# A change to a kernel

A Trainium2 kernel in raw Bass. Each change is traced through the code before it is run; then its result is given, and at the end why.

## The inputs

From the reference program:

~~~python
kernel_name = 'mk_decoder_preln_d1_seqx_r2_945b1c'
~~~

The reference program's inputs, by name, type and shape:

~~~text
x: float32 [4, 1024, 512]
ctx_1024: float32 [4, 64, 512]
mask_Bx1xSxS2_ik1: int32 [4, 1, 1024, 64]
L0_attn_W_qkv: float32 [512, 1536]
L0_attn_W_out: float32 [512, 512]
L0_attn_b_out: float32 [512]
L0_xattn_Wq: float32 [512, 512]
L0_xattn_bq: float32 [512]
L0_xattn_Wk: float32 [512, 512]
L0_xattn_bk: float32 [512]
L0_xattn_Wv: float32 [512, 512]
L0_xattn_bv: float32 [512]
L0_xattn_Wo: float32 [512, 512]
L0_ffn_w1: float32 [512, 2048]
L0_ffn_b1: float32 [2048]
L0_ffn_w2: float32 [2048, 512]
L0_ffn_b2: float32 [512]
~~~

## The kernel

This version passes the check below. Parts that the changes do not touch are left out, as marked.

~~~python
import concourse.bass as bass
from concourse import mybir
from contextlib import ExitStack
P = 128
BATCH, SEQ, E = 4, 1024, 512
EC = E // P
TILE = 512
NB = TILE // P
TILES = BATCH * SEQ // TILE
TILES_PER_BATCH = SEQ // TILE
KEYS = 64
HEADS, HEAD_DIM = 16, 32
PAIRS = HEADS // 2
HEADS_PER_CHUNK = P // HEAD_DIM
# ... lines 15 to 23 left out
SQUARE = 32
LINE = 128
VALUE_BANK = (5, 6, 7, 0)
SELF_BANK = (4, 3)
PROB_BANK = 5
KEY_BANK = (7, 5)
SCORE_BANK = (4, 5, 6, 7, 1, 2, 3, 4)
# ... lines 31 to 36 stand in the diff
LAST_PROJ_BANK = (0, 1, 2, 7)
FIRST_BANK = (0, 1, 5, 3)
def decoder_layer_program(nc, x, ctxT, mask, wqkvT, woutT, b_out, xwqT, bq, xwkT, bk, xwvT, bv, xwoT,
                          w1, b1, w2, b2, out):
    fp32, fp32r, i32 = mybir.dt.float32, mybir.dt.float32r, mybir.dt.int32
    ALU, ACT, AX = mybir.AluOpType, mybir.ActivationFunctionType, mybir.AxisListType
# ... lines 43 to 48 left out
    def cols(n, width=P):
        return slice(n * width, (n + 1) * width)
# ... lines 51 to 53 left out
    keys_dram = nc.dram_tensor("keys_dram", (BATCH, P, EC * KEYS), fp32).ap()
    values_dram = nc.dram_tensor("values_dram", (BATCH, P, E), fp32).ap()
    whole = ExitStack()
    with whole:
# ... lines 58 to 65 left out
        def at(hl, *index):
            return tuple(part[(slice(None),) + index] for part in hl)
        sb, pair, sem = names(whole)
        bank = [whole.enter_context(nc.psum_tensor(f"bank{i}", [P, TILE], fp32)) for i in range(8)]
# ... lines 70 to 72 left out
        zT_parts = sb("zT", [P, 2, EC, TILE], fp32r)
        zT = zT_parts[:, 0, :, :], zT_parts[:, 1, :, :]
# ... lines 75 to 79 left out
        mv1, mv2, mv3 = sb("mv1", [P, NB, 2]), sb("mv2", [P, NB, 2]), sb("mv3", [P, NB, 2])
# ... lines 81 to 92 left out
        ln1, ln2, ln3 = (tuple(sem(f"{n}_{what}") for what in ("stats", "mv", "ve", "rstd", "ready"))
                         for n in ("ln1", "ln2", "ln3"))
        z1_ready, z2_ready, z3_ready = ln1[4], ln2[4], ln3[4]
# ... lines 96 to 121 left out
        def transposed_rows(pe, ready, t, i, to_bank, done):
            pe.wait_ge(ready, NB * t + i + 1)
            for c in range(EC):
                last = pe.transpose(bank[to_bank][:, cols(c)], zn[:, i, cols(c)], ident[:, :])
            last.then_inc(done, 1)
        def transpose_high(act, i, from_bank, done, made, t):
            act.wait_ge(done, NB * t + i + 1)
            act.activation(zT[0][:, :, cols(i)], chunks(bank[from_bank][:, :]), ACT.Copy).then_inc(made, 1)
        def transpose_low(dve, i, from_bank, hi_made, made, t):
            dve.wait_ge(hi_made, NB * t + i + 1)
            dve.tensor_tensor(zT[1][:, :, cols(i)], chunks(bank[from_bank][:, :]), f(zT[0][:, :, cols(i)]),
                              ALU.subtract).then_inc(made, 1)
        def transposed_chunks(pe, t, first_bank):
            pe.wait_ge(z1_ready, NB * (t + 1))
            for c in range(EC):
                for i in range(NB):
                    last = pe.transpose(bank[first_bank + c][:, cols(i)], zn[:, i, cols(c)], ident[:, :])
                last.then_inc(z1T_done, 1)
        def chunk_high(act, t, c, first_bank):
            act.wait_ge(z1T_done, EC * t + c + 1)
            act.activation(zT[0][:, c, :], bank[first_bank + c][:, :], ACT.Copy).then_inc(z1T_hi, 1)
        def chunk_low(dve, t, c, first_bank):
            dve.wait_ge(z1T_hi, EC * t + c + 1)
            dve.tensor_tensor(zT[1][:, c, :], bank[first_bank + c][:, :], f(zT[0][:, c, :]), ALU.subtract
                              ).then_inc(z1T_lo, 1)
        def load_ff_weights(sp, c):
            s = c % STAGES
            sp.dma_start(w1_raw[:, s, :, :], w1[:, cols(c)].rearrange("(c p) n -> p c n", p=P)
                         ).then_inc(w1_loaded[s], 16)
            sp.dma_start(w2_raw[:, s, :], w2[cols(c), :]).then_inc(w2_loaded[s], 16)
        def w1_chunk(c, *k):
            return tuple(w1_parts[(slice(None), c, s) + k] for s in range(2))
        def w1_high(act, c):
            act.wait_ge(w1_loaded[c % STAGES], 16 * (c // STAGES + 1))
            act.activation(w1_chunk(c)[0], w1_raw[:, c % STAGES, :, :], ACT.Copy).then_inc(w1_hi, 1)
# ... lines 157 to 168 left out
        def squares(n, to):
            row, col = divmod(n, QUADS)
            taken = zn[cols(row, SQUARE), :, :].rearrange("p i (c q f) -> p i c q f", c=EC, q=QUADS)
            put = to[cols(col, SQUARE), :, :].rearrange("p c (i q t) -> p i c q t", i=NB, q=QUADS)
            return put[:, :, :, row, :], taken[:, :, :, col, :]
        layer = ExitStack()
        with layer:
# ... lines 176 to 179 left out
            wqk = weight_views(0)
# ... lines 181 to 185 left out
            kb_hi, kb_lo = pair("kb", [P, PAIRS, P])
            vb = pair("vb", [P, PAIRS, P])
# ... lines 188 to 195 left out
            values_done, values_added = sem("values_done"), sem("values_added")
# ... lines 197 to 217 left out
            def stats_ahead(dve, n, blocks):
# ... lines 219 to 221 left out
                for i in blocks:
                    dve.bn_stats(stats1[:, i, :], ahead[i]).then_inc(ln1[0], 1)
            def aggregate(dve, n, mv, ln):
                dve.wait_ge(ln1[0], NB * (n + 1))
                dve.nop(nofuse=True)
                for i in range(NB):
                    dve.bn_aggr(mv[:, i, :], stats1[:, i, :]).then_inc(ln[1], 1)
            def next_stats(dve, t, blocks):
# ... lines 230 to 232 left out
                for i in blocks:
                    dve.bn_stats(stats1[:, i, :], x_in[:, i, :]).then_inc(ln1[0], 1)
            setup = ExitStack()
            with setup:
# ... lines 237 to 248 left out
                for c in range(EC):
                    CHUNKS += [wqkvT[2 * E + c * P:2 * E + (c + 1) * P, :], woutT[cols(c), :]]
                CHUNKS += [w[cols(c), :] for w in (xwvT, xwkT, xwqT, xwoT) for c in range(EC)]
# ... lines 252 to 254 left out
                TARGET = [at(part, n % PARTS) for n in range(SETUP_ONLY)]
                TARGET += [at(w, c) for w in (wk, wq, wo) for c in range(EC)]
                with nc.Block() as block:
# ... lines 258 to 275 left out
                    def _(act):
                        def split_high(n):
# ... lines 278 to 280 left out
                            elif PARTS <= n < SETUP_ONLY:
                                act.wait_ge(part_used, (n - PARTS) // 2 + (1 if n < WVO_CHUNK + 2 * EC else 0))
                            act.activation(TARGET[n][0], raw(n), ACT.Copy).then_inc(split_hi, 1)
                        def evacuate_high(hl, banks, done, made):
                            act.wait_ge(done, 1)
                            for m in range(EC):
                                act.activation(hl[0][:, m, :], bank[banks + m][:, :], ACT.Copy).then_inc(made, 1)
# ... lines 288 to 290 left out
                        for d in range(2):
                            act.activation(ctx2[0][:, :, :, d, :], ctx_raw[:, :, :, :], ACT.Copy
# ... lines 293 to 295 left out
                        evacuate_high(wqk, 0, wqk_done, wqk_hi)
# ... lines 297 to 306 left out
                    def _(dve):
# ... lines 308 to 325 left out
                        dve.wait_ge(ln1[0], NB)
                        for i in range(NB):
                            dve.bn_aggr(mv1[:, i, :], stats1[:, i, :]).then_inc(ln1[1], 1)
                        for n in range(12, 16):
                            split_low(n)
                        norm_rows(dve, lambda i: x_in[:, i, :], mv1, rstd1, ln1, 0)
                        evacuate_low(wqk, 0, wqk_hi, wqk_lo)
# ... lines 333 to 342 left out
                    def _(pool):
                        for blocks in (kb_lo[:, 0:EC, :], kb_lo[:, EC:PAIRS, :], *(part_[:, :, :] for part_ in (kb_hi, *vb))):
# ... lines 345 to 353 left out
                        norm_rstd(pool, mv1, ve1, rstd1, ln1, 0)
                        pool.wait_ge(shaped, 2)
                    @block.tensor
                    def _(pe):
                        def fold(first_chunk, banks, done):
                            for c in range(EC):
                                n = first_chunk + 2 * c
                                pe.wait_ge(split_hi, n + 2)
                                for m in range(EC):
                                    pe.matmul(bank[banks + m][:, :], part[0][:, n % PARTS, cols(m)],
                                              part[0][:, (n + 1) % PARTS, :], start=c == 0, stop=False)
                                pe.wait_ge(split_lo, n + 2)
                                for m in range(EC):
                                    pe.matmul(bank[banks + m][:, :], part[1][:, n % PARTS, cols(m)],
                                              part[0][:, (n + 1) % PARTS, :], start=False, stop=False)
                                    last = pe.matmul(bank[banks + m][:, :], part[0][:, n % PARTS, cols(m)],
                                                     part[1][:, (n + 1) % PARTS, :], start=False, stop=c == EC - 1)
                                last.then_inc(part_used if c < EC - 1 else done, 1)
                        def value_share(b, c):
                            return product(pe, bank[b][:, :], at(ctx2, c, b),
                                           at(part, (VALUES_CHUNK + c) % PARTS), c == 0, c == EC - 1)
# ... lines 375 to 395 left out
            with both:
                sb, pair, sem = names(both)
                yv = pair("yv", [P, EC, TILE])
                HALVES = cols(0, P // 2), cols(1, P // 2)
                act_in = sb("act_in", [P, 3, TILE])
                keysT = act_in[:, 0:2, :].rearrange("p s (b c k) -> p (s b) c k", b=BATCH // 2, c=EC)
# ... lines 402 to 410 left out
                y_done, s1_done, v_done, pT_done, pv_done = (
                    sem("y_done"), sem("s1_done"), sem("v_done"), sem("pT_done"), sem("pv_done"))
                q_done, s2_done, o_done = sem("q_done"), sem("s2_done"), sem("o_done")
                y_hi, v_hi, pT_hi, q_hi, o_hi = sem("y_hi"), sem("v_hi"), sem("pT_hi"), sem("q_hi"), sem("o_hi")
                y_lo, v_lo, pT_lo, q_lo, o_lo = sem("y_lo"), sem("v_lo"), sem("pT_lo"), sem("q_lo"), sem("o_lo")
                s1_large, s1_masked, s1_max, s1_bias, s1_exp, s1_den, s1_rden, prob_ready = (
                    sem("s1_large"), sem("s1_masked"), sem("s1_max"), sem("s1_bias"), sem("s1_exp"), sem("s1_den"),
                    sem("s1_rden"), sem("prob_ready"))
                s2_masked, attn_full, attn_lo = sem("s2_masked"), sem("attn_full"), sem("attn_lo")
                keys_done, keys_out, keys_stored = sem("keys_done"), sem("keys_out"), sem("keys_stored")
                kv_loaded, kv_hi, kv_ready = sem("kv_loaded"), sem("kv_hi"), sem("kv_ready")
                x_biased, x1_ready = sem("x_biased"), sem("x1_ready")
                BLOCKS, SECOND = [], []
                for h in range(HEADS_PER_CHUNK):
                    r = cols(h, HEAD_DIM)
                    own, other, low = (
                        part_[cols(at_rows, HEAD_DIM), :, :].rearrange("p (m o) n -> p m o n", o=2)
                        [:, :, h // 2, cols(h % 2, KEYS)]
                        for part_, at_rows in ((kb_hi, h), (kb_hi, (h + 2) % HEADS_PER_CHUNK), (kb_lo, h)))
                    BLOCKS.append(((own, low), keys_now[r, :, :]))
                    SECOND.append((other, keys_now[r, :, :]))
                for h in range(HEADS_PER_CHUNK):
                    r = cols(h % 2, KEYS)
                    BLOCKS.append((
                        tuple(v[r, :, :].rearrange("p (m o) n -> p m o n", o=2)[:, :, h // 2, cols(h, HEAD_DIM)]
# ... lines 436 to 440 left out
                def key_chunk(m):
                    return bank[KEY_BANK[m // 2]][:, cols(m % 2, BATCH * KEYS)]
                def pipeline(engine, step, last_step, peeled=0):
                    step(0, None, 0)
                    step(1, 0, 1)
                    with engine.Fori(0, (TILES - 2 - peeled) // 2) as n:
                        for u in range(2):
                            step(2 * n + u + 2, 2 * n + u + 1, u)
                    for t in range(TILES - peeled, TILES):
                        step(t, t - 1, t % 2)
# ... lines 451 to 456 stand in the diff
                    return not (isinstance(a, int) and a >= TILES - 2)
                with nc.Block() as block:
                    @block.sync
                    def _(sp):
                        def load_mask(t):
                            for d in range(2):
                                sp.dma_start(mask_i[d * KEYS:(d + 1) * KEYS, :], mask[t, :, :]
                                             ).then_inc(mask_loaded, 16)
                        def load_kv(t):
                            batch = t // TILES_PER_BATCH
                            sp.dma_start(keys_now[:, :, :].rearrange("p c k -> p (c k)"), keys_dram[batch, :, :]
# ... lines 468 to 471 left out
                        for b in range(BATCH):
                            sp.wait_ge(values_added, b + 1)
                            sp.dma_start(values_dram[b, :, :], values[b]).then_inc(values_stored, 16)
                        sp.dma_start(b2_row[:, :], b2.partition_broadcast(P)).then_inc(b_loaded, 16)
                        def step(a, b, par):
                            if b is not None:
                                sp.wait_ge(kv_ready, len(BLOCKS) * (b + 1))
                                load_kv(b + 1)
                            if more(a):
                                sp.wait_ge(z1_turned, NB * (a + 1))
                                if first(a):
# ... lines 483 to 485 left out
                                for r in range(QUADS):
                                    for q in range(QUADS):
                                        sp.dma_start(
                                            z1_cols[cols(q, SQUARE), :, :].rearrange(
                                                "f c (r n) -> f c r n", r=QUADS)[:, :, r, :],
                                            raws[cols(r, SQUARE), 0:NB, :].rearrange(
                                                "f c (q n) -> f c q n", q=QUADS)[:, :, q, :]
                                            ).then_inc(z1_moved, 16)
                            if twice_more(a):
                                sp.wait_ge(z1_moved, MOVES * (a + 1))
                                load_ahead(sp, a + 2)
# ... lines 497 to 502 stand in the diff
                                    sp.dma_start(x_in[:, i, :], x2_dram[i, :, :]).then_inc(x_loaded[i], 16)
                            else:
                                for i in range(NB):
                                    sp.wait_ge(x1_ready, NB * a + i + 1)
                                    load_x(sp, a + 1, i)
# ... lines 508 to 516 stand in the diff
                        def store_x2(b, slot):
                            for i in range(NB):
                                sp.wait_ge(x2_ready, NB * b + i + 1)
                                sp.dma_start(x2_dram[b * NB + i, :, :], resid[:, slot, i, :]
                                             ).then_inc(x2_stored[i], 16)
                        def last_step(b):
                            for c in range(STAGES):
# ... lines 524 to 526 left out
                    def _(pool):
                        def silu_low(b, j):
                            pool.wait_ge(attn_full, PAIRS * b + j + 1)
                            pool.tensor_tensor(attn[1][:, j % 4, :], act_in[:, j % 3, :], f(attn[0][:, j % 4, :]),
                                               ALU.subtract).then_inc(attn_lo, 1)
                        def step(a, b, par):
                            if first(a):
# ... lines 534 to 539 stand in the diff
                                pool.wait_ge(x_loaded[i], 16 * (a + 1))
                                pool.tensor_tensor(x_in[:, i, :], x_in[:, i, :], bout_row[:, :], ALU.add
                                                   ).then_inc(x_biased, 1)
                            if b is not None:
# ... lines 544 to 549 stand in the diff
                            norm_rstd(pool, mv2, ve2, rstd2, ln2, a)
                            if twice_more(a):
                                norm_rstd(pool, mv1, ve1, rstd1, ln1, a + 2)
                        def last_step(b):
                            norm_rstd(pool, mv3, ve3, rstd3, ln3, 0)
                            for j in range(PAIRS):
                                silu_low(b, j)
                        pipeline(pool, step, last_step, peeled=2)
                    @block.scalar
# ... lines 559 to 565 stand in the diff
                        def o_high(b, m, banks=OUT_BANK):
                            act.wait_ge(o_done, EC * b + m + 1)
                            act.activation(qo[0][:, m, :], bank[banks[m]][:, :], ACT.Copy).then_inc(o_hi, 1)
                        def silu(b, j):
                            act.wait_ge(s2_masked, PAIRS * b + j + 1)
                            act.activation(attn[0][:, j % 4, :], act_in[:, j % 3, :], ACT.Silu)
                            act.activation(act_in[:, j % 3, :], act_in[:, j % 3, :], ACT.Silu
                                           ).then_inc(attn_full, 1)
                        def keys_high(b):
                            act.wait_ge(kv_loaded, 32 * (b + 1))
                            for hi, source in SECOND + [(hi, source) for (hi, _), source in BLOCKS]:
                                act.activation(hi, source, ACT.Copy).then_inc(kv_hi, 1)
# ... lines 578 to 587 left out
                        def z1_high(c):
                            act.activation(by_blocks(zT[0], c), by_quads(c), ACT.Copy).then_inc(z1T_hi, 1)
                        def step(a, b, par):
                            if b is not None:
# ... lines 592 to 594 left out
                                if not first(b):
# ... lines 596 to 599 left out
                                if not first(b):
                                    for c in range(1, EC):
                                        z1_high(c)
                                for j in range(4):
                                    silu(b, j)
                            if b is not None and first(b):
                                y_high(a, EC - 1)
# ... lines 607 to 618 stand in the diff
                                o_high(b, 1)
                                silu(b, 4)
# ... lines 621 to 627 stand in the diff
                                silu(b, 6)
                                v_high(a, 2)
                                v_high(a, 3)
                                silu(b, 7)
# ... lines 632 to 637 stand in the diff
                                        act.wait_ge(keys_done, m // 2 + 1)
                                    act.activation(keysT[:, :, m, :], key_chunk(m).rearrange(
                                        "p (b k) -> p b k", b=BATCH), ACT.Identity, bias=bk_col[:, m:m + 1]
                                        ).then_inc(keys_out, 1)
                            if first(a):
                                y_high(1, 0)
                                y_high(1, 1)
                                for i in range(NB):
                                    act.wait_ge(z2T_done, i + 1)
                                    act.activation(attn[0][:, :, cols(i)], chunks(bank[FIRST_Z2_BANK[i]][:, :]),
                                                   ACT.Copy).then_inc(z2T_hi, 1)
# ... lines 649 to 678 left out
                    @block.vector
                    def _(dve):
                        def low(hl, m, from_bank, hi_made, made, value):
                            dve.wait_ge(hi_made, value)
                            dve.tensor_tensor(hl[1][:, m, :], bank[from_bank][:, :], f(hl[0][:, m, :]),
                                              ALU.subtract).then_inc(made, 1)
# ... lines 685 to 691 stand in the diff
                                dve.wait_ge(values_done, b + 1)
                                dve.tensor_tensor(values[b], bank[b][:, :], bv_row[:, :], ALU.add
                                                  ).then_inc(values_added, 1)
                        def o_low(b, m, banks=OUT_BANK):
                            low(qo, m, banks[m], o_hi, o_lo, EC * b + m + 1)
                        def q_low(b, m):
# ... lines 698 to 702 left out
                        def mask_scores(b, j, banks=SCORE_BANK):
                            dve.wait_ge(s2_done, PAIRS * b + j + 1)
                            if j >= 3:
                                dve.wait_ge(attn_lo, PAIRS * b + j - 2)
                            dve.scalar_tensor_tensor(act_in[:, j % 3, :], bank[banks[j]][:, :], CROSS_SCALE,
                                                     mask_f[:, :], ALU.mult, ALU.mult).then_inc(s2_masked, 1)
                        def x1_rows(i, par):
                            return resid[:, par, i, :]
                        def start_step(b):
                            dve.wait_ge(kv_hi, len(SECOND + BLOCKS) * b + len(SECOND) + HEADS_PER_CHUNK)
                            for (hi, lo), source in BLOCKS[:HEADS_PER_CHUNK]:
                                dve.tensor_tensor(lo, source, f(hi), ALU.subtract).then_inc(kv_ready, 1)
                        def z1_low(a, c):
                            dve.wait_ge(z1T_hi, EC * a + c + 1)
                            dve.tensor_tensor(by_blocks(zT[1], c), by_quads(c), f(by_blocks(zT[0], c)), ALU.subtract
                                              ).then_inc(z1T_lo, 1)
                        def rows_ahead(n, b):
                            if b is not None:
                                dve.wait_ge(z2T_done, NB * (b + 1))
                            norm_rows(dve, lambda i: ahead[i], mv1, rstd1, ln1, n)
                            dve.wait_ge(z1_ready, NB * (n + 1))
                            dve.nop(nofuse=True)
                        def turn(a, blocks):
                            if more(a):
                                for i in blocks:
                                    dve.transpose(turned[:, :, i, :], zn[:, i, :].rearrange(
                                        "p (b f) -> p b f", f=SQUARE)).then_inc(z1_turned, 1)
# ... lines 730 to 733 left out
                        def values_low(b):
                            dve.wait_ge(kv_hi, len(SECOND + BLOCKS) * (b + 1))
                            for (hi, lo), source in BLOCKS[HEADS_PER_CHUNK:]:
                                dve.tensor_tensor(lo, source, f(hi), ALU.subtract).then_inc(kv_ready, 1)
                        def step(a, b, par):
                            if b is not None:
                                if first(b):
                                    rows_ahead(a + 1, b)
                                    mask_now(b)
                                start_step(b)
                                if more(a) and not first(b):
                                    rows_ahead(a + 1, b)
                                q_low(b, 0)
                                q_low(b, 1)
                                if not first(b):
                                    mask_now(b)
                                q_low(b, 2)
                                if not first(b):
                                    z1_low(a, 0)
                                q_low(b, EC - 1)
# ... lines 754 to 763 stand in the diff
                                add_values()
                                stats_ahead(dve, 1, range(NB))
                            if b is not None:
                                turn(a, range(2, NB))
                            if b is not None and first(b):
                                y_low(a, EC - 1)
# ... lines 770 to 787 stand in the diff
                                                  ).then_inc(s1_masked, 1)
                            dve.wait_ge(s1_masked, NB * (a + 1))
                            dve.reduce_max(nmax[:, :], prob[:, :, :], AX.X, negate=True).then_inc(s1_max, 1)
# ... lines 791 to 798 stand in the diff
                            dve.reciprocal(rden[:, :], den[:, :]).then_inc(s1_rden, 1)
                            dve.wait_ge(s1_rden, a + 1)
                            for i in range(NB):
                                dve.tensor_scalar(prob[:, i, :], prob[:, i, :], rden[:, i:i + 1], None, ALU.mult
                                                  ).then_inc(prob_ready, 1)
                            if b is not None:
                                for i in range(2):
                                    v_low(a, i)
                                    o_low(b, i)
# ... lines 808 to 815 stand in the diff
                            if b is not None:
                                mask_scores(b, 7)
# ... lines 818 to 825 stand in the diff
                                if b is not None and not first(b):
# ... lines 827 to 832 stand in the diff
                                if b is not None and i in (1, 2):
                                    o_low(b, i + 1)
                                dve.bn_stats(stats[:, i, :], x1_rows(i, par)).then_inc(ln2[0], 1)
                            dve.wait_ge(ln2[0], NB * (a + 1))
                            dve.nop(nofuse=True)
                            for i in range(NB):
# ... lines 839 to 841 left out
                            elif not more(a):
                                next_stats(dve, TILES, (0, 1))
                            norm_rows(dve, lambda i: x1_rows(i, par), mv2, rstd2, ln2, a)
                            if b is not None:
                                second_residual(dve, b, 0, 1 - par)
                                second_residual(dve, b, 1, 1 - par)
                            if b is not None:
                                second_residual(dve, b, 2, 1 - par)
                            if first(a):
                                y_low(1, 0)
                                y_low(1, 1)
                                for i in range(NB):
                                    dve.wait_ge(z2T_hi, i + 1)
                                    dve.tensor_tensor(attn[1][:, :, cols(i)], chunks(bank[FIRST_Z2_BANK[i]][:, :]),
                                                      f(attn[0][:, :, cols(i)]), ALU.subtract).then_inc(z2T_lo, 1)
# ... lines 857 to 860 left out
                            if twice_more(a):
                                stats_ahead(dve, a + 2, (2, 3))
                                aggregate(dve, a + 2, mv1, ln1)
                            elif not more(a):
                                next_stats(dve, TILES, (2, 3))
                            if b is not None:
                                second_residual(dve, b, 3, 1 - par)
                        def last_step(b):
                            aggregate(dve, TILES, mv3, ln3)
# ... lines 870 to 873 left out
                            values_low(b)
# ... lines 875 to 895 left out
                            o_low(b, 3, LAST_OUT_BANK)
                            transpose_low(dve, 3, FIRST_BANK[3], z3T_hi, z3T_lo, 0)
                        pipeline(dve, step, last_step, peeled=2)
                    @block.tensor
                    def _(pe):
                        def project(to_bank, lhs, rhs, done):
# ... lines 902 to 909 stand in the diff
                            for n in range(2):
                                j = 2 * m + n
                                pe.matmul(bank[banks[j]][:, :], kb_lo[:, j, :], qo[n][:, m, :],
                                          start=True, stop=False)
                                pe.matmul(bank[banks[j]][:, :], kb_hi[:, j, :], qo[n][:, m, :],
                                          start=False, stop=True).then_inc(s2_done, 1)
                        def cross_output(b, m, banks=OUT_BANK):
                            pe.wait_ge(attn_lo, PAIRS * b + 2 * m + 2)
                            for n in range(2):
                                j = 2 * m + n
                                last = product(pe, bank[banks[m]][:, :], at(vb, j), at(attn, j % 4),
                                               n == 0, n == 1)
                            last.then_inc(o_done, 1)
                        def output_share(i, c, banks=PROJ_BANK):
                            last = product(pe, bank[banks[i]][:, :], at(qo, c, cols(i)), at(wo, c),
# ... lines 925 to 927 left out
                        def queries(b, chunks_):
                            pe.wait_ge(z2T_lo, NB * (b + 1))
                            for m in chunks_:
                                if m < 2 and not first(b):
                                    pe.wait_ge(x2_ready, NB * b - 2 + m)
                                if first(b):
                                    pe.wait_ge(y_lo, EC + min(m, 2) + 1)
                                    project(m, lambda c: at(wq, c, cols(m)), lambda c: at(attn, c), q_done)
                                else:
                                    project(m, lambda c: at(wq, c, cols(m)), lambda c: at(zT, c), q_done)
                        def step(a, b, par):
                            if b is not None:
                                queries(b, range(EC))
                                if not first(b):
                                    pe.wait_ge(x2_ready, NB * b)
                                pe.wait_ge(kv_ready, len(BLOCKS) * b + HEADS_PER_CHUNK)
                                for m in range(2):
                                    pe.wait_ge(q_lo, 2 * (EC * b + m + 1))
# ... lines 946 to 956 stand in the diff
                                    if m == 0:
                                        pe.wait_ge(z1T_lo, EC * a + c + 1)
                                    if c == 0:
                                        pe.wait_ge(q_lo, 2 * (EC * b + m + 1))
                                    last = product(pe, bank[m][:, :], at(wqk, c, cols(m)), at(zT, c),
                                                   c == 0, c == EC - 1)
# ... lines 963 to 969 stand in the diff
                                for c in range(EC):
                                    pe.matmul(self_scores(i, slice(None)), yv[0][:, c, cols(i)],
                                              zT_parts[:, :, c, cols(i)], start=c == 0, stop=False)
                                    last = pe.matmul(self_scores(i, 1), yv[1][:, c, cols(i)],
# ... lines 974 to 982 stand in the diff
                                pe.wait_ge(s1_masked, NB * (a + 1))
# ... lines 984 to 990 stand in the diff
                                last = pe.transpose(bank[PROB_BANK][:, cols(i)], prob[:, i, :], ident[:, :])
                            last.then_inc(pT_done, 1)
                            if b is not None:
# ... lines 994 to 999 stand in the diff
                            for i in range(NB):
                                pe.wait_ge(v_lo, NB * a + max(i, 1) + 1)
                                product(pe, bank[BLOCK_BANK[i]][:, :], at(probT, cols(i)), at(yv, i), True, True
                                        ).then_inc(pv_done, 1)
                            if b is not None:
                                cross_output(b, 2)
                                cross_output(b, 3)
                                if first(b):
# ... lines 1008 to 1012 left out
                                        output_share(i, c)
                            else:
                                for m in range(EC):
                                    for c in range(EC):
                                        last = product(pe, key_chunk(m), at(wk, c, cols(m)),
                                                       at(ctx2, c, slice(None), 0), c == 0, c == EC - 1)
                                    if m % 2 == 1:
# ... lines 1020 to 1031 stand in the diff
                            if b is not None:
                                for c in range(EC):
                                    output_share(3, c)
                        def last_step(b):
                            queries(b, range(3))
                            pe.wait_ge(kv_ready, len(BLOCKS) * b + HEADS_PER_CHUNK)
                            pe.wait_ge(q_lo, 2 * (EC * b + 1))
# ... lines 1039 to 1046 left out
                            pe.wait_ge(s2_masked, PAIRS * b + 2)
                            cross_scores(2, LAST_SCORE_BANK)
                            pe.wait_ge(kv_ready, len(BLOCKS) * (b + 1))
                            cross_output(b, 0, LAST_OUT_BANK)
                            pe.wait_ge(q_lo, 2 * (EC * b + 4))
                            pe.wait_ge(s2_masked, PAIRS * b + 4)
                            cross_scores(3, LAST_SCORE_BANK)
                            transposed_rows(pe, z3_ready, 0, 2, FIRST_BANK[2], z3T_done)
                            pe.wait_ge(s2_masked, PAIRS * b + 6)
# ... lines 1056 to 1060 left out
                            pe.wait_ge(s2_masked, PAIRS * (b + 1))
# ... lines 1062 to 1073 left out
        with feed:
# ... lines 1075 to 1095 left out
            with nc.Block() as block:
                @block.sync
                def _(sp):
                    def step(t, more, par):
# ... lines 1100 to 1116 left out
                        elif more:
# ... lines 1118 to 1128 left out
                def _(pool):
# ... lines 1130 to 1144 left out
                    def step(t, more, par):
# ... lines 1146 to 1152 left out
                        elif more:
# ... lines 1154 to 1159 left out
                def _(act):
                    def step(t, more, par):
# ... lines 1162 to 1173 left out
                        if more:
                            act.wait_ge(z3_turned, TURNS * (t + 1))
                            for c in range(EC):
                                act.activation(zT[0][:, c, :], z3_cols[:, c, :], ACT.Copy).then_inc(z3T_hi, 1)
# ... lines 1178 to 1180 left out
                def _(dve):
                    def step(t, more, par):
# ... lines 1183 to 1207 left out
                        if more:
                            for c in range(EC):
                                dve.wait_ge(z3T_hi, EC * (t + 1) + c + 1)
                                dve.tensor_tensor(zT[1][:, c, :], z3_cols[:, c, :], f(zT[0][:, c, :]), ALU.subtract
# ... lines 1212 to 1219 left out
                def _(pe):
                    def up(t, c):
# ... lines 1222 to 1225 left out
                        for k in range(EC):
                            last = product(pe, bank[4 + c % 3][:, :], w1_chunk(c, k), at(zT, k),
                                           k == 0, k == EC - 1)
                        last.then_inc(up_done, 1)
                    def down(t, c):
# ... lines 1231 to 1235 left out
                        elif c == 0:
                            pe.wait_ge(out_ready, NB * t)
                        for i in range(NB):
                            last = product(pe, bank[i][:, :], at(hid, c % 4, cols(i)), at(w2p, c),
# ... lines 1240 to 1280 left out
~~~

## The check

Each version is built for the chip and then run in the instruction-level simulator with its race detector on. The run must end, and the outputs must be finite and agree with the reference within bounds. A version can fail by a data race, a semaphore race, a deadlock, NaN or inf, wrong values, a read of memory that it has not written, or a refusal by the build. The simulator fills memory that was never written with NaN and refuses most reads of bytes that still belong to an earlier tile.

## Change 1, to the kernel above

~~~diff
--- before.py
+++ after.py
@@ -31,6 +31,7 @@
 OUT_BANK = (7, 0, 1, 5)
 BLOCK_BANK = (2, 3, 4, 6)
 FIRST_Z2_BANK = (4, 6, 7, 5)
+FIRST_Y_BANK = (4, 1, 2, 3)
 PROJ_BANK = (7, 0, 1, 5)
 LAST_SCORE_BANK = (6, 7, 4, 5, 2, 6, 3, 4)
 LAST_OUT_BANK = (7, 6, 4, 6)
@@ -451,6 +452,8 @@
                     last_step(TILES - 1)
                 def first(t):
                     return isinstance(t, int) and t == 0
+                def y_bank(a, m):
+                    return FIRST_Y_BANK[m] if first(a) else m
                 def more(a):
                     return not (isinstance(a, int) and a == TILES - 1)
                 def twice_more(a):
@@ -497,6 +500,10 @@
                             if b is not None:
                                 sp.wait_ge(s2_masked, PAIRS * (b + 1))
                                 load_mask(b + 1)
+                            if b is None:
+                                sp.wait_ge(keys_out, EC)
+                                sp.dma_start(keys_dram.rearrange("b p n -> p b n"),
+                                             keysT.rearrange("p b c k -> p b (c k)")).then_inc(keys_stored, 16)
                             if isinstance(a, int) and a == TILES - 1:
                                 for i in range(NB):
                                     sp.wait_ge(x1_ready, NB * a + i + 1)
@@ -508,9 +515,6 @@
                             if b is not None:
                                 store_x2(b, 1 - par)
                             else:
-                                sp.wait_ge(keys_out, EC)
-                                sp.dma_start(keys_dram.rearrange("b p n -> p b n"),
-                                             keysT.rearrange("p b c k -> p b (c k)")).then_inc(keys_stored, 16)
                                 sp.wait_ge(keys_stored, 16)
                                 sp.wait_ge(values_stored, 16 * BATCH)
                                 load_kv(0)
@@ -534,6 +538,8 @@
                                 norm_rstd(pool, mv1, ve1, rstd1, ln1, 1)
                             if more(a):
                                 pool.wait_ge(z1_ready, NB * (a + 2))
+                                if b is not None and first(b):
+                                    pool.wait_ge(kv_ready, HEADS_PER_CHUNK)
                             else:
                                 pool.wait_ge(z2_ready, NB * a)
                             for i in range(NB):
@@ -544,6 +550,7 @@
                                 for j in range(8):
                                     silu_low(b, j)
                             else:
+                                pool.wait_ge(prob_ready, NB)
                                 for c in range(EC):
                                     pool.tensor_tensor(wo[1][:, c, :], raw(WO_CHUNK + c), f(wo[0][:, c, :]),
                                                        ALU.subtract).then_inc(wo_lo, 1)
@@ -559,7 +566,7 @@
                     def _(act):
                         def y_high(a, m):
                             act.wait_ge(y_done, EC * a + m + 1)
-                            act.activation(yv[0][:, m, :], bank[m][:, :], ACT.Copy).then_inc(y_hi, 1)
+                            act.activation(yv[0][:, m, :], bank[y_bank(a, m)][:, :], ACT.Copy).then_inc(y_hi, 1)
                         def v_high(a, i):
                             act.wait_ge(v_done, NB * a + i + 1)
                             act.activation(yv[0][:, i, :], bank[VALUE_BANK[i]][:, :], ACT.Copy).then_inc(v_hi, 1)
@@ -607,12 +614,15 @@
                             else:
                                 for m in range(EC):
                                     y_high(a, m)
+                            if b is None:
+                                v_high(a, 0)
                             act.wait_ge(s1_bias, a + 1)
                             for i in range(NB):
                                 act.activation(prob[:, i, :], prob[:, i, :], ACT.Exp, bias=nbias[:, i:i + 1],
                                                scale=SELF_SCALE, accum_out=sums[:, i:i + 1]
                                                ).then_inc(s1_exp, 1)
-                            v_high(a, 0)
+                            if b is not None:
+                                v_high(a, 0)
                             v_high(a, 1)
                             if b is not None:
                                 o_high(b, 0)
@@ -621,7 +631,6 @@
                                 silu(b, 5)
                             else:
                                 v_high(a, 2)
-                                v_high(a, 3)
                             act.wait_ge(pT_done, a + 1)
                             act.activation(probT[0][:, :], bank[PROB_BANK][:, :], ACT.Copy).then_inc(pT_hi, 1)
                             if b is not None:
@@ -632,6 +641,7 @@
                                 o_high(b, 2)
                                 o_high(b, 3)
                             else:
+                                v_high(a, 3)
                                 z1_high_now(1)
                                 for m in range(EC):
                                     if m % 2 == 0:
@@ -685,7 +695,7 @@
                         def v_low(a, i):
                             low(yv, i, VALUE_BANK[i], v_hi, v_lo, NB * a + i + 1)
                         def y_low(a, m):
-                            low(yv, m, m, y_hi, y_lo, EC * a + m + 1)
+                            low(yv, m, y_bank(a, m), y_hi, y_lo, EC * a + m + 1)
                         def add_values():
                             dve.wait_ge(bias_loaded, 64)
                             for b in range(BATCH):
@@ -754,10 +764,13 @@
                                 if not first(b):
                                     for c in range(1, EC):
                                         z1_low(a, c)
-                                values_low(b)
+                                if not first(b):
+                                    values_low(b)
                                 dve.wait_ge(mask_ready, b + 1)
                                 for j in range(3):
                                     mask_scores(b, j)
+                                if first(b):
+                                    values_low(b)
                                 turn(a, range(2))
                                 mask_scores(b, 3)
                             else:
@@ -770,18 +783,22 @@
                             else:
                                 for m in range(EC):
                                     y_low(a, m)
-                                    if b is None and m == 0:
-                                        aggregate(dve, 1, mv1, ln1)
+                                    if b is None:
+                                        if m == 0:
+                                            aggregate(dve, 1, mv1, ln1)
+                                        elif m == 1:
+                                            rows_ahead(1, None)
+                                        elif m == 2:
+                                            turn(a, range(3))
+                                        else:
+                                            turn(a, [3])
                             if b is None:
-                                rows_ahead(1, None)
-                                turn(a, range(2))
+                                v_low(a, 0)
                             for i in range(NB):
                                 if i % 2 == 0:
                                     dve.wait_ge(s1_done, 2 * a + i // 2 + 1)
                                 dve.tensor_tensor(prob[:, i, :], self_scores(i, 0), causal[:, :], ALU.add
                                                   ).then_inc(s1_large, 1)
-                                if b is None and i == 1:
-                                    turn(a, [2])
                             for i in range(NB):
                                 dve.wait_ge(s1_large, NB * a + i + 1)
                                 dve.tensor_tensor(prob[:, i, :], self_scores(i, 1), prob[:, i, :], ALU.add
@@ -791,8 +808,6 @@
                             dve.wait_ge(s1_max, a + 1)
                             dve.tensor_scalar(nbias[:, :], nmax[:, :], SELF_SCALE, None, ALU.mult
                                               ).then_inc(s1_bias, 1)
-                            if b is None:
-                                turn(a, [3])
                             dve.wait_ge(s1_exp, NB * (a + 1))
                             dve.tensor_scalar(den[:, :], sums[:, :], DEN_EPS, None, ALU.add).then_inc(s1_den, 1)
                             dve.wait_ge(s1_den, a + 1)
@@ -808,8 +823,8 @@
                                 for j in range(4, 7):
                                     mask_scores(b, j)
                             else:
-                                for i in range(NB):
-                                    v_low(a, i)
+                                v_low(a, 1)
+                                v_low(a, 2)
                             dve.wait_ge(pT_hi, a + 1)
                             dve.tensor_tensor(probT[1][:, :], bank[PROB_BANK][:, :], f(probT[0][:, :]), ALU.subtract
                                               ).then_inc(pT_lo, 1)
@@ -818,8 +833,7 @@
                                 v_low(a, 2)
                                 v_low(a, 3)
                             else:
-                                for c in range(EC):
-                                    z1_low(1, c)
+                                v_low(a, 3)
                             dve.wait_ge(x_biased, NB * (a + 1))
                             for i in range(NB):
                                 dve.wait_ge(pv_done, NB * a + i + 1)
@@ -827,6 +841,9 @@
                                     dve.wait_ge(x2_stored[i], 16 * b)
                                 dve.tensor_tensor(x1_rows(i, par), bank[BLOCK_BANK[i]][:, :], x_in[:, i, :],
                                                   ALU.add).then_inc(x1_ready, 1)
+                            if b is None:
+                                for c in range(EC):
+                                    z1_low(1, c)
                             dve.wait_ge(x1_ready, NB * (a + 1))
                             dve.nop(nofuse=True)
                             for i in range(NB):
@@ -902,8 +919,8 @@
                             for c in range(EC):
                                 last = product(pe, bank[to_bank][:, :], lhs(c), rhs(c), c == 0, c == EC - 1)
                             last.then_inc(done, 1)
-                        def y_rows(m):
-                            project(m, lambda c: at(wqk, c, cols(m)), lambda c: at(zT, c), y_done)
+                        def y_rows(a, m):
+                            project(y_bank(a, m), lambda c: at(wqk, c, cols(m)), lambda c: at(zT, c), y_done)
                         def value_rows(i):
                             project(VALUE_BANK[i], lambda c: at(zT, c, cols(i)), lambda c: at(wvo, c), v_done)
                         def cross_scores(m, banks=SCORE_BANK):
@@ -946,11 +963,12 @@
                                     cross_scores(m)
                             if b is not None and first(b):
                                 pe.wait_ge(q_lo, 2 * EC * (b + 1))
-                                y_rows(EC - 1)
+                                y_rows(a, EC - 1)
                             elif b is None:
                                 for m in range(EC):
-                                    pe.wait_ge(values_added, m + 1)
-                                    y_rows(m)
+                                    if m > 0:
+                                        pe.wait_ge(values_added, m + 1)
+                                    y_rows(a, m)
                             else:
                                 for m, c in [(m, 0) for m in range(EC)] + [(m, c) for m in range(EC)
                                                                            for c in range(1, EC)]:
@@ -963,7 +981,7 @@
                                     if c == EC - 1:
                                         last.then_inc(y_done, 1)
                             if b is not None:
-                                pe.wait_ge(s2_masked, PAIRS * b + 4)
+                                pe.wait_ge(s2_masked, PAIRS * b + 2)
                             value_rows(0)
                             pe.wait_ge(y_lo, EC * (a + 1))
                             for i in range(NB):
@@ -974,9 +992,12 @@
                                                      zT[0][:, c, cols(i)], start=False, stop=c == EC - 1)
                                 if i % 2 == 1:
                                     last.then_inc(s1_done, 1)
+                            if b is not None:
+                                pe.wait_ge(s2_masked, PAIRS * b + 3)
                             value_rows(1)
                             if b is not None:
                                 pe.wait_ge(kv_ready, len(BLOCKS) * (b + 1))
+                                pe.wait_ge(s2_masked, PAIRS * b + 4)
                                 cross_output(b, 0)
                                 cross_output(b, 1)
                                 cross_scores(2)
@@ -984,7 +1005,6 @@
                                 cross_scores(3)
                             else:
                                 value_rows(2)
-                                value_rows(3)
                             pe.wait_ge(prob_ready, NB * (a + 1))
                             pe.wait_ge(v_lo, NB * a + 1)
                             for i in range(NB):
@@ -994,6 +1014,9 @@
                                 for i in (2, 3):
                                     pe.wait_ge(o_lo, EC * b + i - 1)
                                     value_rows(i)
+                            else:
+                                pe.wait_ge(values_added, 1)
+                                value_rows(3)
                             pe.wait_ge(pT_lo, a + 1)
                             if b is not None:
                                 pe.wait_ge(s2_masked, PAIRS * (b + 1))
@@ -1020,12 +1043,12 @@
                                         last.then_inc(keys_done, 1)
                             if first(a):
                                 pe.wait_ge(z1T_lo, 2 * EC)
-                                y_rows(0)
-                                y_rows(1)
+                                y_rows(1, 0)
+                                y_rows(1, 1)
                                 pe.wait_ge(keys_out, EC)
                                 for i in range(NB):
                                     transposed_rows(pe, z2_ready, a, i, FIRST_Z2_BANK[i], z2T_done)
-                                y_rows(2)
+                                y_rows(1, 2)
                             else:
                                 for i in range(NB):
                                     transposed_rows(pe, z2_ready, a, i, BLOCK_BANK[i], z2T_done)
~~~

### Trace

1. Hunks in order.
- Constant `FIRST_Y_BANK = (4, 1, 2, 3)` and helper `y_bank(a, m)`: PSUM bank of y for tile 0 only.
- SP: the `keys_dram` store moves ahead of the x loads in the first step; `keys_out`, `keys_stored`, `keysT`.
- Pool: a new wait `kv_ready >= HEADS_PER_CHUNK` when b is 0; a new wait `prob_ready >= NB` before the `wo` low split.
- ACT: `y_high` reads `y_bank`; in the first step `v_high(a, 0)` moves before `act.wait_ge(s1_bias, a + 1)`; `v_high(a, 3)` moves after the `pT_hi` copy.
- DVE: `y_low` reads `y_bank`; `values_low` moves behind three `mask_scores` for b = 0; `rows_ahead` and `turn` move among the `y_low` calls; `v_low(a, 0)` moves before the `s1_done` waits; `v_low` 1, 2 and 3 are spread; `z1_low(1, c)` moves behind the x1 additions.
- PE: `y_rows(a, m)` uses `y_bank`, with no `values_added` wait at m = 0; the `s2_masked` waits become +2, +3 and +4; `value_rows(3)` moves behind the prob transposes with `values_added >= 1`.

2. Bank map of tile 0. `add_values` reads `bank[b]` for b = 0..3. y goes to banks 4, 1, 2, 3. For m = 1, 2, 3 PE waits `values_added` 2, 3, 4, which cover banks 1, 2, 3. Bank 4 is not a values bank, so m = 0 needs no such wait. Bank 4's earlier user belongs to the setup block, whose lines are partly left out. `value_rows(3)` writes bank 0 after `pe.wait_ge(values_added, 1)`, so the values there have been read. Both sides of the evacuation use the same helper: `bank[y_bank(a, m)]` in `y_high`, and `low(yv, m, y_bank(a, m), ...)`. For tile 1, `y_bank(1, m)` returns m. This closes.

3. Bank 4 again: `SELF_BANK = (4, 3)`. PE waits `y_lo >= 4` before the score matmuls, so DVE has finished reading y from banks 4 and 3. This closes on `pe.wait_ge(y_lo, EC * (a + 1))`.

4. ACT in tile 0. Its order is now `y_high(0, 0..3)`, then `v_high(0, 0)`, then `act.wait_ge(s1_bias, 1)`. The added call is `act.wait_ge(v_done, 1)` followed by `act.activation(yv[0][:, 0, :], bank[5][:, :], ACT.Copy)`. The destination `yv[0][:, 0, :]` is where `y_high(0, 0)` put chunk 0 of y, since it writes `yv[0][:, m, :]` with m = 0. Question: are all readers of that y chunk finished when `v_done` reaches 1?

5. The readers of y chunk 0 high are two. DVE reads `f(hl[0][:, 0, :])` in `y_low(0, 0)`. PE reads `yv[0][:, c, cols(i)]` at c = 0 for i = 0, 1, 2, 3 in the score loops. PE issues in this order:
- `y_rows(0, 0..3)`
- `value_rows(0)`, whose last matmul increments `v_done` to 1
- `pe.wait_ge(y_lo, 4)`
- score loops for i = 0..3, with `s1_done` rising to 1 after i = 1 and to 2 after i = 3

So `v_done = 1` comes before the first score matmul, and the increment says nothing about the scores.

6. Could another wait hold ACT back? Before `v_high(0, 0)` ACT waits only on `y_done` 1..4 and `v_done` 1 among these lines; both come from PE ahead of the scores. The `s1_bias` wait used to stand in front of it. `s1_bias` comes from DVE after `s1_max`, which follows `s1_masked` and the `s1_done` waits, so it implied that all scores had been read out. That ordering is lost for b None; for b not None the call still stands behind `s1_bias`. Nothing orders ACT's write of `yv[0][:, 0, :]` with PE's reads of the same bytes. The engines run independent streams that meet only through semaphores, as the Trainium skill's page "Trainium Architecture — The Big Picture" states.

7. Could PE's reads come first by dependency? PE needs `y_lo = 4`, which waits on DVE: `y_low(0, 0)`, `aggregate`, `y_low(0, 1)`, `rows_ahead(1, None)`, `y_low(0, 2)`, `turn(a, range(3))`, `y_low(0, 3)`, `turn(a, [3])`. That is long work, while ACT may write as soon as `v_done` is 1. The likely timing therefore puts V rows into chunk 0 before the scores read it, and the scores would be formed from V in place of y. DVE's read in `y_low(0, 0)` is not ordered before the ACT write either, since `values_added`, waited on by PE at m = 1, comes from DVE before `y_low(0, 0)`.

8. DVE in tile 0. `v_low(a, 0)` now runs right after the y lows and before `dve.wait_ge(s1_done, 1)`. It waits `v_hi >= 1`, then writes `yv[1][:, 0, :]`. PE reads `yv[1][:, c, cols(i)]` at c = 0 in the second score matmul. `v_hi = 1` does not depend on any score. This is a second unordered write, on the low half of the pair, with the same cause.

9. Does the order stall instead? PE's scores need `y_lo` 4, and DVE produces it before `v_low(0, 0)`. ACT's `v_high(0, 0)` needs only `v_done` 1. No cycle arises, so both writes do execute.

10. Remaining places, PE at b >= 0. `value_rows(0)` writes bank 5, which is `SCORE_BANK[1]`, so +2 suffices. `value_rows(1)` writes bank 6, which is `SCORE_BANK[2]`, so +3 suffices. `cross_output(b, 0)` writes bank 7, which is `SCORE_BANK[3]`, so +4 suffices. `SELF_BANK[0]` = 4 is `SCORE_BANK[0]`, covered by +2. These close.

11. First-step tail. PE writes the prob transposes to bank 5 after `v_lo >= 1`. `value_rows(3)` then raises `v_done` to 4. ACT's `v_high(a, 3)` follows the `pT_hi` copy, and DVE's `v_low(a, 3)` follows the `pT_lo` subtract. PE waits `pT_lo >= 1`, then `v_lo` 2, 2, 3, 4. Nothing there waits on a later item. `v_high` 1 and 2 stay behind `s1_bias`, so only chunk 0 is affected.

12. SP waits `keys_out >= EC` before the x loads. ACT makes `keys_out` after `z1_high_now(1)`, and SP's z1 moves are issued earlier in the step. Pool's `prob_ready` wait needs nothing that Pool produces later among the printed lines. For b = 0, `kv_ready >= 4` is made by `start_step`, which waits on `kv_hi`. `mask_scores(b, 3)` needs one `attn_lo`, from `silu_low(0)` after that wait. No cycle shows.

13. Forecast: the fault met first lies in tile 0, where ACT's early `v_high(0, 0)` overwrites `yv[0][:, 0, :]` while DVE and the PE score matmuls still have to read y there. `v_low(0, 0)` does the same to `yv[1][:, 0, :]`. The accesses are unordered on every schedule, so the race detector should report a data race before the wrong values are compared.

Verdict before the run: it fails with a data race (chance of passing: 3 in 100).

### Result

The version failed with a data race.

~~~text
RaceCondition: Single-core race (core 0)
WRITE(yv_hi) without proper synchronization with prior op READ(yv_hi) which is DVE instruction #63, but this WRITE is only synchronized with DVE instructions through #58.
Prior Instruction I-1786 : DVE TensorTensor wait:S[y_hi]>=1 out=[dt.float32r@yv_lo_set:[[2048, 128], [1, 512]]] in=[dt.float32@bank4_set:[[512, 128], [1, 512]], dt.float32@yv_hi_set:[[2048, 128], [1, 512]]] op=AluOpType.subtract  update:S[y_lo]++1
Current Instruction I-1293 : ACT Activation wait:S[v_done]>=1 out=[dt.float32r@yv_hi_set:[[2048, 128], [1, 512]]] in=[dt.float32@bank5_set:[[512, 128], [1, 512]], 0, 1, 0] func=ActivationFunctionType.Copy  update:S[v_hi]++1
~~~

## Trying a fix

Steps 4 to 8 found it. ACT I-1293, waiting `v_done` >= 1, is `v_high(0, 0)`; it writes `yv_hi` from bank5 while DVE #63, I-1786, is the bank4 `y_low(0, 0)`. ACT is synchronized with DVE only through #58.

~~~diff
--- before.py
+++ after.py
@@ -616,4 +616,5 @@
                                     y_high(a, m)
                             if b is None:
+                                act.wait_ge(s1_done, 2 * (a + 1))
                                 v_high(a, 0)
                             act.wait_ge(s1_bias, a + 1)
~~~

`s1_done` reaches 2 only after the last score matmul, and PE starts the scores after `y_lo` 4. So ACT's write follows both reader groups, and `v_low(0, 0)` follows through `v_hi` 1. PE's scores need nothing after the new wait, so no cycle arises. `v_high(0, 0)` stays ahead of `s1_bias`. The main risk is a second fault from the earlier `turn` calls or moved loads, whose buffers are partly left out. Chance of passing: 82 in 100.

The patched version passed the check.

The run confirms that no race is left with `v_high(0, 0)` ahead of `s1_bias`; the patched version was not run on a chip. The patch cures the fault in both halves. It gives up the overlap of that copy with the score matmuls, and `v_low(0, 0)` now keeps DVE's first two score additions waiting for `s1_done` 2 instead of 1.

## Why change 1 failed

A write needs a semaphore path from every earlier reader of the bytes on another engine; the rule comes from the code and the message. Before the change `s1_bias` gave that path, since DVE issues it after `y_low` and after the `s1_done` waits.

A chip is exposed to the same race: engines meet only through semaphores (architecture page), so the scores can read value rows instead of y; not run.

The trace in hindsight. The forecast was right. Steps 4 to 6 and 8 decided it, and step 7 reached the exact pair of the message. One item of step 7 is false: `turn(a, [3])` stands after `y_low(0, 3)` in the loop, so `y_lo` reaches 4 without it; the conclusion does not rest on that item.

The early `v_low(0, 0)` of step 8 stays early in the patched version. It is ordered there because the `v_hi` that it waits for now comes after `s1_done` 2. Step 2 left bank 4's earlier user in the setup block open. The patched version keeps `FIRST_Y_BANK` and passes, which settles the doubt for the simulator, as it does for the waits of steps 10 to 12. Step 7's likely timing was a guess about schedule; no run shows it.

To carry over. When an evacuation into a reused buffer is moved ahead of a wait, list every reader of the old contents on all engines, and check that the remaining wait is raised after those reads. A producer's "done" count, such as `v_done` here, says that the new data exists, but nothing about reads that the producer's engine issues after the counted instruction.
